# Interleaving the row-number scatters with the edge gathers on the GpSimd queue

A Trainium2 kernel in raw Bass, reviewed for correctness before it was run.

## The reference

~~~python
import numpy as np
import jax
import jax.numpy as jnp
def _softmax(x, axis=-1):
    return jax.nn.softmax(x, axis=axis)
def _gelu(x):
    return jax.nn.gelu(x, approximate=True)
def _silu(x):
    return jax.nn.silu(x)
def _sigmoid(x):
    return jax.nn.sigmoid(x)
def _layernorm(x, axis=-1, eps=1e-05):
    m = jnp.mean(x, axis=axis, keepdims=True)
    v = jnp.var(x, axis=axis, keepdims=True)
    return (x - m) / jnp.sqrt(v + eps)
def _scatter_add(tgt, idx, src, axis=0):
    return tgt.at[idx].add(src)
def _segment_sum(src, seg, n):
    return jax.ops.segment_sum(src, seg, n)
kernel_name = 'mk_gnn_preln_d1_gnn_r64_4a9130'
def setup_inputs(seed: int=0):
    np.random.seed(seed)
    _w = jnp.asarray
    def _rec_inputs():
        import jax
        import jax.numpy as jnp
        _gk = jax.random.key(seed)
        x = -0.0003713 + 1 * jax.random.normal(jax.random.fold_in(_gk, 1), (50000, 256), jnp.float32)
        src = jax.random.randint(jax.random.fold_in(_gk, 2), (12500,), 0, 50000, jnp.int32)
        dst = jnp.minimum((50000 * jax.random.uniform(jax.random.fold_in(_gk, 3), (12500,)) ** 2.0).astype(jnp.int32), 49999)
        _o = jnp.argsort(dst, stable=True)
        src = src[_o]
        dst = dst[_o]
        edge_type_2 = jax.random.randint(jax.random.fold_in(_gk, 12), (12500,), 0, 2, jnp.int32)
        edge_weight = jax.random.uniform(jax.random.fold_in(_gk, 13), (12500,), jnp.float32, 0.0, 0.999999)
        return (x, src, dst, edge_type_2, edge_weight)
    x, src, dst, edge_type_2, edge_weight = _rec_inputs()
    def _L0_gnn_setup():
        import jax, jax.numpy as jnp
        import numpy as np
        N, E = (50000, 12500)
        IN_CH, H, C = (256, 8, 32)
        HID = H * C
        T = 2
        FFN = 4 * HID
        EPS = 1e-05
        def _layernorm(h, g, b):
            mu = jnp.mean(h, axis=-1, keepdims=True)
            var = jnp.mean(jnp.square(h - mu), axis=-1, keepdims=True)
            return (h - mu) * jax.lax.rsqrt(var + EPS) * g + b
        def _gat_forward(x, edge_index, edge_type, edge_weight, W_src, W_dst, att_src, att_dst, bias, ln1_g, ln1_b, ln2_g, ln2_b, ffn_W1, ffn_b1, ffn_W2, ffn_b2):
            n = x.shape[0]
            loop = jnp.arange(n, dtype=edge_index.dtype)
            src = jnp.concatenate([edge_index[0], loop])
            dst = jnp.concatenate([edge_index[1], loop])
            etype = jnp.concatenate([edge_type, jnp.zeros((n,), edge_type.dtype)])
            ew = jnp.concatenate([edge_weight, jnp.ones((n,), edge_weight.dtype)])
            x_src = (x @ W_src.T).reshape(n, H, C)
            x_dst = (x @ W_dst.T).reshape(n, H, C)
            xs_j = x_src[src]
            xd_i = x_dst[dst]
            a_s = att_src[etype]
            a_d = att_dst[etype]
            alpha = jnp.sum(xs_j * a_s, axis=-1) + jnp.sum(xd_i * a_d, axis=-1)
            alpha = jnp.where(alpha >= 0, alpha, 0.2 * alpha)
            m = jax.lax.stop_gradient(jax.ops.segment_max(alpha, dst, num_segments=n))
            a = jnp.exp(alpha - m[dst])
            denom = jax.ops.segment_sum(a, dst, num_segments=n)
            a = a / denom[dst]
            a = a * ew[:, None]
            msg = xs_j * a[:, :, None]
            out = jax.ops.segment_sum(msg, dst, num_segments=n)
            out = out.reshape(n, H * C) + bias
            h = _layernorm(out + x, ln1_g, ln1_b)
            ff = jax.nn.gelu(h @ ffn_W1.T + ffn_b1, approximate=False) @ ffn_W2.T + ffn_b2
            return _layernorm(h + ff, ln2_g, ln2_b)
        key = jax.random.key(seed)
        ks = jax.random.split(key, 16)
        s_in = 1.0 / np.sqrt(IN_CH)
        s_h = 1.0 / np.sqrt(HID)
        return {'x': jax.random.normal(ks[0], (N, IN_CH), jnp.float32), 'edge_index': jax.random.randint(ks[1], (2, E), 0, N, jnp.int32), 'edge_type': jax.random.randint(ks[2], (E,), 0, T, jnp.int32), 'edge_weight': jax.random.uniform(ks[3], (E,), jnp.float32), 'W_src': jax.random.normal(ks[4], (H * C, IN_CH), jnp.float32) * s_in, 'W_dst': jax.random.normal(ks[5], (H * C, IN_CH), jnp.float32) * s_in, 'att_src': jax.random.normal(ks[6], (T, H, C), jnp.float32) * (1.0 / np.sqrt(C)), 'att_dst': jax.random.normal(ks[7], (T, H, C), jnp.float32) * (1.0 / np.sqrt(C)), 'bias': jnp.zeros((HID,), jnp.float32), 'ln1_g': jnp.ones((HID,), jnp.float32), 'ln1_b': jnp.zeros((HID,), jnp.float32), 'ln2_g': jnp.ones((HID,), jnp.float32), 'ln2_b': jnp.zeros((HID,), jnp.float32), 'ffn_W1': jax.random.normal(ks[8], (FFN, HID), jnp.float32) * s_h, 'ffn_b1': jnp.zeros((FFN,), jnp.float32), 'ffn_W2': jax.random.normal(ks[9], (HID, FFN), jnp.float32) * (1.0 / np.sqrt(FFN)), 'ffn_b2': jnp.zeros((HID,), jnp.float32)}
    _L0_gnn_all = _L0_gnn_setup()
    _L0_gnn_in = {k: v for k, v in _L0_gnn_all.items() if k in ('W_src', 'W_dst', 'att_src', 'att_dst', 'bias', 'ln1_g', 'ln1_b', 'ln2_g', 'ln2_b', 'ffn_W1', 'ffn_b1', 'ffn_W2', 'ffn_b2')}
    del _L0_gnn_all
    return {'x': x, 'src': src, 'dst': dst, 'edge_type_2': edge_type_2, 'edge_weight': edge_weight, 'L0_gnn_W_src': _L0_gnn_in['W_src'], 'L0_gnn_W_dst': _L0_gnn_in['W_dst'], 'L0_gnn_att_src': _L0_gnn_in['att_src'], 'L0_gnn_att_dst': _L0_gnn_in['att_dst'], 'L0_gnn_bias': _L0_gnn_in['bias'], 'L0_gnn_ln1_g': _L0_gnn_in['ln1_g'], 'L0_gnn_ln1_b': _L0_gnn_in['ln1_b'], 'L0_gnn_ln2_g': _L0_gnn_in['ln2_g'], 'L0_gnn_ln2_b': _L0_gnn_in['ln2_b'], 'L0_gnn_ffn_W1': _L0_gnn_in['ffn_W1'], 'L0_gnn_ffn_b1': _L0_gnn_in['ffn_b1'], 'L0_gnn_ffn_W2': _L0_gnn_in['ffn_W2'], 'L0_gnn_ffn_b2': _L0_gnn_in['ffn_b2']}
def reference(x, src, dst, edge_type_2, edge_weight, L0_gnn_W_src, L0_gnn_W_dst, L0_gnn_att_src, L0_gnn_att_dst, L0_gnn_bias, L0_gnn_ln1_g, L0_gnn_ln1_b, L0_gnn_ln2_g, L0_gnn_ln2_b, L0_gnn_ffn_W1, L0_gnn_ffn_b1, L0_gnn_ffn_W2, L0_gnn_ffn_b2):
    import jax
    import jax.numpy as jnp
    def _L0_gnn_ref(x, edge_index, edge_type, edge_weight, W_src, W_dst, att_src, att_dst, bias, ln1_g, ln1_b, ln2_g, ln2_b, ffn_W1, ffn_b1, ffn_W2, ffn_b2):
        import jax, jax.numpy as jnp
        import numpy as np
        N, E = (50000, 12500)
        IN_CH, H, C = (256, 8, 32)
        HID = H * C
        T = 2
        FFN = 4 * HID
        EPS = 1e-05
        def _layernorm(h, g, b):
            mu = jnp.mean(h, axis=-1, keepdims=True)
            var = jnp.mean(jnp.square(h - mu), axis=-1, keepdims=True)
            return (h - mu) * jax.lax.rsqrt(var + EPS) * g + b
        def _gat_forward(x, edge_index, edge_type, edge_weight, W_src, W_dst, att_src, att_dst, bias, ln1_g, ln1_b, ln2_g, ln2_b, ffn_W1, ffn_b1, ffn_W2, ffn_b2):
            n = x.shape[0]
            loop = jnp.arange(n, dtype=edge_index.dtype)
            src = jnp.concatenate([edge_index[0], loop])
            dst = jnp.concatenate([edge_index[1], loop])
            etype = jnp.concatenate([edge_type, jnp.zeros((n,), edge_type.dtype)])
            ew = jnp.concatenate([edge_weight, jnp.ones((n,), edge_weight.dtype)])
            x_src = (x @ W_src.T).reshape(n, H, C)
            x_dst = (x @ W_dst.T).reshape(n, H, C)
            xs_j = x_src[src]
            xd_i = x_dst[dst]
            a_s = att_src[etype]
            a_d = att_dst[etype]
            alpha = jnp.sum(xs_j * a_s, axis=-1) + jnp.sum(xd_i * a_d, axis=-1)
            alpha = jnp.where(alpha >= 0, alpha, 0.2 * alpha)
            m = jax.lax.stop_gradient(jax.ops.segment_max(alpha, dst, num_segments=n))
            a = jnp.exp(alpha - m[dst])
            denom = jax.ops.segment_sum(a, dst, num_segments=n)
            a = a / denom[dst]
            a = a * ew[:, None]
            msg = xs_j * a[:, :, None]
            out = jax.ops.segment_sum(msg, dst, num_segments=n)
            out = out.reshape(n, H * C) + bias
            h = _layernorm(out + x, ln1_g, ln1_b)
            ff = jax.nn.gelu(h @ ffn_W1.T + ffn_b1, approximate=False) @ ffn_W2.T + ffn_b2
            return _layernorm(h + ff, ln2_g, ln2_b)
        return _gat_forward(x, edge_index, edge_type, edge_weight, W_src, W_dst, att_src, att_dst, bias, ln1_g, ln1_b, ln2_g, ln2_b, ffn_W1, ffn_b1, ffn_W2, ffn_b2)
    edge_index = jnp.stack([src, dst])
    h = jnp.maximum(_layernorm(x, axis=-1), 0.0)
    x = x + _L0_gnn_ref(h, edge_index, edge_type_2, edge_weight, L0_gnn_W_src, L0_gnn_W_dst, L0_gnn_att_src, L0_gnn_att_dst, L0_gnn_bias, L0_gnn_ln1_g, L0_gnn_ln1_b, L0_gnn_ln2_g, L0_gnn_ln2_b, L0_gnn_ffn_W1, L0_gnn_ffn_b1, L0_gnn_ffn_W2, L0_gnn_ffn_b2)
    return x
_drawn_inputs = setup_inputs
def setup_inputs(seed=0):
    import zlib
    import numpy as np
    out = dict(_drawn_inputs(seed))
    spreads = {'L0_gnn_bias': (0.0, 0.1),
     'L0_gnn_ln1_g': (1.0, 0.2),
     'L0_gnn_ln1_b': (0.0, 0.1),
     'L0_gnn_ln2_g': (1.0, 0.2),
     'L0_gnn_ln2_b': (0.0, 0.1),
     'L0_gnn_ffn_b1': (0.0, 0.1),
     'L0_gnn_ffn_b2': (0.0, 0.1)}
    factors = {}
    for name, (base, spread) in spreads.items():
        noise = np.random.default_rng([zlib.crc32(name.encode()), seed]).standard_normal(out[name].shape)
        drawn = base * np.exp(spread * noise) if base else spread * noise
        out[name] = jnp.asarray(drawn.astype(out[name].dtype))
    for name, factor in factors.items():
        out[name] = (out[name] * factor).astype(out[name].dtype)
    return out
~~~

## The kernel before

This version passed the check below.

Parts that the change does not touch are left out, as marked.

~~~python
from contextlib import ExitStack
import numpy as np
import concourse.bass as bass
from concourse import mybir
F32 = mybir.dt.float32
F32R = mybir.dt.float32r
I32 = mybir.dt.int32
ALU = mybir.AluOpType
ACT = mybir.ActivationFunctionType
AX = mybir.AxisListType.X
P = 128
TG = 4
GR = TG * P
HEADS = 8
BLOCKS = P // HEADS
EPS = 1e-5
BIG = 1e30
class Step:
    def __init__(self, k, off, turn=2):
        self.k, self.off, self.turn = k, off, turn
    def __add__(self, d):
        return Step(self.k, self.off + d, self.turn)
    def __sub__(self, d):
        return Step(self.k, self.off - d, self.turn)
    @property
    def n(self):
        return self.turn * self.k + self.off
    def before(self, bufs):
        return (self.turn // bufs) * self.k + self.off // bufs
    @property
    def half(self):
        return self.before(2)
    @property
    def par(self):
        return self.off % 2
    def exists(self, count):
        return not isinstance(self.n, int) or 0 <= self.n < count
def chunks(j):
    return [Step(j.k, 2 * j.off + q, 2 * j.turn) for q in range(2)]
def wait_count(eng, sem, count):
    if not (isinstance(count, int) and count <= 0):
        eng.wait_ge(sem, count)
AB = 4
LAG = 2
XB = 4
RB = 4
MB = 4
SB = 19
SBN = 4
RO = 4
SPLITS = 9
NB = 4
TURN_AT = (1, 8)
RSTD_AT = (8, 20, 84)
STATS2_AT = 12
RELU2_AT = 26
def steps(eng, body, first, last, lo, hi, turn=2):
    for s in range(first, lo):
        body(Step(0, s, turn))
    if hi > lo:
        with eng.Fori(lo // turn, hi // turn) as k:
            for s in range(turn):
                body(Step(k, s, turn))
    for s in range(max(lo, hi), last):
        body(Step(0, s, turn))
def build(nc, x, ends_cols, next_cols, type_cols, weight_cols, dst_line, w_src_t, w_dst_t,
          att_src, att_dst, bias, g1, b1, g2, b2, g1_cols, b1_cols, w1_t, ffn_b1_cols, w2_t, ffn_b2, out):
    NROWS, D = x.shape
    NT = NROWS // P
    NG = NT // TG
    NCH = next_cols.shape[1]
    EP = NCH * P
    BW = EP // BLOCKS
    NPAIR = NCH // 2
    C = D // HEADS
    KC = D // P
    F = w1_t.shape[1]
    MF = F // P
    SC = 2 * HEADS
    WV = D + 2 * SC
    EMPTY = EP
    assert D == KC * P and NT % TG == 0 and NCH % 2 == 0 and NCH < P and EP % BLOCKS == 0 and NPAIR > RELU2_AT and NCH > RSTD_AT[2] and D == 2 * P
    sums = nc.dram_tensor("sums", (EP + P, D), F32, kind="Internal").ap()
    row_of = [nc.dram_tensor(f"row_of_{i}", (NROWS + P, 1), I32, kind="Internal").ap() for i in range(RB)]
    msgs = nc.dram_tensor("msgs", (EP, D), F32, kind="Internal").ap()
    line = nc.dram_tensor("line", (EP + 2, 1), I32, kind="Internal").ap()
    s_src = nc.dram_tensor("s_src", (EP, 1), I32, kind="Internal").ap()
    s_type = nc.dram_tensor("s_type", (EP, 1), I32, kind="Internal").ap()
    s_weight = nc.dram_tensor("s_weight", (EP, 1), I32, kind="Internal").ap()
    x_tiles = x.rearrange("(p t) d -> p t d", p=P)
    out_tiles = out.rearrange("(p t) d -> p t d", p=P)
    line_row = line.rearrange("e o -> o e")
    with ExitStack() as ctx:
        def sb(name, shape, dt=F32):
            return ctx.enter_context(nc.sbuf_tensor(name, shape, dt))
        def sem(name):
            return ctx.enter_context(nc.semaphore(name))
        proj = [sb(f"proj_{n}", [P, KC, WV], F32R) for n in ("hi", "lo")]
        lift = [sb(f"lift_{n}", [P, KC, D], F32R) for n in ("hi", "lo")]
        ffn1 = [sb(f"ffn1_{n}", [P, KC, F], F32R) for n in ("hi", "lo")]
        ffn2 = [sb(f"ffn2_{n}", [P, MF, D], F32R) for n in ("hi", "lo")]
        ident = sb("ident", [P, P])
        ones, eps, unread = (sb(name, [P, 1]) for name in ("ones", "eps", "unread"))
        rows = sb("rows", [P, 6, D])
        hidden_bias = sb("hidden_bias", [P, MF])
        minus_half = sb("minus_half", [P, 2 * TG])
        node_rows = sb("node_rows", [P, NT], I32)
        xt = [sb(f"xt_{n}", [P, KC, GR], F32R) for n in ("hi", "lo")]
        zt = [sb(f"zt_{n}", [P, 2, KC, GR], F32R) for n in ("hi", "lo")]
        act_hi = sb("act_hi", [P, AB, GR], F32R)
        act_lo = sb("act_lo", [P, AB, GR], F32R)
        xb = sb("xb", [P, XB, TG, D])
        h = sb("h", [P, 2, TG, D])
        stat = sb("stat", [P, TG, 6])
        mv = sb("mv", [P, 4, TG, 2])
        newton = sb("newton", [P, 4, TG])
        root = sb("root", [P, 4, TG])
        rstd = sb("rstd", [P, 4, TG])
        shift = sb("shift", [P, 4, TG])
        n_stat, n_mv = sb("n_stat", [P, TG, 6]), sb("n_mv", [P, TG, 2])
        n_var, n_mm = sb("n_var", [P, 2, TG]), sb("n_mm", [P, 2, TG])
        n_rstd, n_shift = sb("n_rstd", [P, 2, TG]), sb("n_shift", [P, 2, TG])
        ARENA = 23040
        arena = sb("arena", [P, ARENA])
        used = [0]
        def part(dims, dt=None):
            n = int(np.prod(dims))
            a = arena[:, used[0]:used[0] + n]
            used[0] += n
            assert used[0] <= ARENA
            if dt is not None:
                a = a.bitcast(dt)
            if len(dims) == 2:
                a = a.rearrange("p (a b) -> p a b", a=dims[0])
            if len(dims) == 3:
                a = a.rearrange("p (a b c) -> p a b c", a=dims[0], b=dims[1])
            return a
        edge_ends = part([NCH, 2], I32)
        src_i, dst_i = edge_ends[:, :, 0], edge_ends[:, :, 1]
        next_i, type_i = part([NCH], I32), part([NCH], I32)
        ew, type_1, type_0, last = (part([NCH]) for _ in range(4))
        dst_f = part([NCH + 1])
        target_f = part([NCH])
        records = part([NCH, 2], I32)
        target_i, place_i = records[:, :, 0], records[:, :, 1]
        trash, flag_f = part([1]), part([1])
        flag_i = part([1], I32)
        g1_col, b1_col = part([KC]), part([KC])
        upper, lower = part([NCH]), part([NCH])
        chunk_base, place_trash = part([1]), part([1])
        chunk_i, fix_pos = part([2], I32), part([1], I32)
        line_ch = part([P + 2], I32)
# ... lines 153 to 167 left out
        msg_late = arena[:, edges_end:edges_end + (SB - SBN) * 2 * D].rearrange("p (a b) -> p a b", b=D)
        assert edges_end + (SB - SBN) * 2 * D <= used[0]
        both = part([2 * NCH, HEADS])
        alpha, own = both[:, 0:NCH, :], both[:, NCH:2 * NCH, :]
# ... lines 172 to 175 left out
        rec_out = arena[:, records_at:records_at + 2 * RO * D].rearrange("p (a b) -> p a b", a=2 * RO)
        assert 2 * RO * D <= 2 * HEADS * P
        fix_ends = prob[:, 0:4, :].rearrange("p (a h) e -> p a (h e)", a=2)
        fix_rec = prob[:, 4:6, :].rearrange("p h e -> p (h e)")
        other_rows = prob[:, 6:2 * HEADS, :].rearrange("p h e -> p (h e)")[:, 0:(RB - 1) * NT].bitcast(I32).rearrange("p (b t) -> p b t", b=RB - 1)
        edge_p, own_p = prob[:, 0:HEADS, :], prob[:, HEADS:2 * HEADS, :]
        distance, eq = part([4, P]), part([4, P])
# ... lines 183 to 188 left out
        used[0] = edges_end
        all_dst, all_num = part([EP], I32), part([BW], I32)
        w1, w2, w_lift = part([KC, F]), part([MF, D]), part([KC, D])
        cmp_a = xb[:, 0, :, :].rearrange("p t d -> p (t d)")[:, 0:BW]
        cmp_b = xb[:, 1, :, :].rearrange("p t d -> p (t d)")[:, 0:BW]
        counts = h[:, 0, 0, 0:2 * BLOCKS]
        number_f = h[:, 0, 1, 0:NCH]
        rank_f = h[:, 0, 2, 0:NCH]
# ... lines 197 to 210 left out
        def pb(name):
            return ctx.enter_context(nc.psum_tensor(name, [P, 2, 512], F32))
# ... lines 213 to 240 left out
        x_in = [sem(f"x_in_{i}") for i in range(NB)]
        rows_stored = [sem(f"rows_stored_{i}") for i in range(RB)]
        gathered = [sem(f"gathered_{i}") for i in range(XB)]
        msg_loaded = [sem(f"msg_loaded_{i}") for i in range(SB)]
# ... lines 245 to 252 left out
        def load_ends(eng, c):
            eng.dma_start(fix_ends[c:NCH:2, :, :], sums[0:EP].rearrange("(j p c) d -> c j p d", p=P, c=2)[c][:, 0:P:P - 1, :]).then_inc(fix_in, 16)
        def node_buf(g):
            return (g.off + NPAIR) % NB
# ... lines 257 to 329 left out
        PAIR_LOOP = (NPAIR, NPAIR, XB)
        SUM_LOOP = (NPAIR, NPAIR, SB)
        NODE_LOOP = (NG, NG, 4)
        block = ctx.enter_context(nc.Block())
        @block.sync
        def _(sp):
# ... lines 336 to 350 left out
            sp.dma_start(sums[EMPTY:EMPTY + P, :], rows[:, 0, :]).then_inc(empty_stored, 16)
            for i in range(RB):
                sp.dma_start(row_of[i][0:NROWS, :].rearrange("(p t) o -> p (t o)", p=P), node_rows[:, :]).then_inc(rows_cleared, 16)
            sp.wait_ge(line_in, 16)
            sp.wait_ge(in_order, 1)
            sp.dma_start(line_ch[0:NCH, :], bass.AP(line.tensor, 0, [[P, NCH], [1, P + 2]])).then_inc(line_ch_in, 16)
            def load_nodes(g):
# ... lines 358 to 363 left out
                sp.dma_start(xb[:, b, :, :], x_tiles[:, bass.ds(TG * g.n, TG), :]).then_inc(x_in[b], 16)
            def pair(j):
                if not j.exists(NPAIR):
                    return
# ... lines 368 to 371 left out
                if 0 <= g < NB:
                    load_nodes(Step(0, g, 4))
            steps(sp, pair, 0, NPAIR, *PAIR_LOOP)
            def load_pair(j):
                if not j.exists(NPAIR):
# ... lines 377 to 386 left out
            def sum_pair(j):
                load_pair(j + SB - 1)
                if j.exists(NPAIR):
                    sp.wait_ge(rec_made, j.n + 1)
                    sp.dma_start(sums[0:EP].rearrange("(j p c) d -> j p c d", p=P, c=2)[j.n],
                                 rec_out[:, 2 * (j.off % RO):2 * (j.off % RO) + 2, :]).then_inc(agg_stored[j.off % RO], 16)
            steps(sp, sum_pair, 1 - SB, NPAIR, *SUM_LOOP)
            def nodes(i):
                g, o = i + 4, i - 1
# ... lines 396 to 401 left out
            load_ends(sp, 0)
            steps(sp, nodes, 0, NG + 1, *NODE_LOOP)
            sp.wait_ge(stored[0], 16 * ((NG + 1) // 2))
            if NG > 1:
                sp.wait_ge(stored[1], 16 * (NG // 2))
        @block.gpsimd
        def _(pool):
            pool.memset(ident[:, :], 0.0).then_inc(consts, 1)
            pool.memset(ones[:, :], 1.0).then_inc(consts, 1)
            pool.memset(eps[:, :], EPS).then_inc(consts, 1)
            pool.memset(minus_half[:, :], -0.5).then_inc(consts, 1)
            pool.memset(node_rows[:, :], EMPTY).then_inc(empty_set, 1)
            pool.iota(target_i, pattern=[[P, NCH]], base=0, channel_multiplier=1).then_inc(consts, 1)
            pool.iota(place_i.rearrange("p (j c) -> p j c", c=2), pattern=[[2 * P, NPAIR], [1, 2]], base=0, channel_multiplier=2).then_inc(consts, 1)
            pool.iota(chunk_i[:, 0:1], pattern=[[1, 1]], base=0, channel_multiplier=1).then_inc(consts, 1)
            pool.iota(chunk_i[:, 1:2], pattern=[[1, 1]], base=EP + 1, channel_multiplier=1).then_inc(consts, 1)
            pool.memset(bounds, 1.0).then_inc(consts, 1)
            pool.iota(flag_i, pattern=[[1, 1]], base=NROWS, channel_multiplier=1).then_inc(consts, 1)
            pool.wait_ge(consts, 10)
            pool.affine_select(out=ident[:, :], in_=ident[:, :], compare_op=ALU.not_equal, fill=1.0, base=0,
                               pattern=[[-1, P]], channel_multiplier=1).then_inc(consts, 1)
            pool.affine_select(out=upper, in_=bounds[:, 0, :], compare_op=ALU.is_gt, fill=0.0, base=0,
                               pattern=[[1, NCH]], channel_multiplier=-1).then_inc(consts, 1)
            pool.affine_select(out=lower, in_=bounds[:, 1, :], compare_op=ALU.is_gt, fill=0.0, base=0,
                               pattern=[[-1, NCH]], channel_multiplier=1).then_inc(consts, 1)
            pool.wait_ge(flag_done, 1)
            pool.wait_ge(line_in, 16)
            pool.wait_ge(cols_in, 16 * 4)
            disorder = pool.value_load(flag_i[0:1, 0:1], min_val=0, max_val=EP)
            with pool.If(disorder > 0):
                pool.wait_ge(weights_split, 2 * KC)
                pool.dma_start(all_dst, line_row[0:1, 1:EP + 1].to_broadcast([P, EP])).then_inc(all_in, 16)
                pool.iota(all_num, pattern=[[1, BW]], base=0, channel_multiplier=0).then_inc(num_ready, 1)
                pool.wait_ge(ranked, 2)
                pool.wait_ge(all_in, 16)
                pool.wait_ge(num_ready, 1)
                with pool.Fori(0, NCH) as c:
                    for n, a in enumerate((rank_i, rank1_i, src_i, dst_i, type_i, ew.bitcast(I32))):
                        pool.tensor_copy(moved[:, n:n + 1], a[:, bass.ds(c, 1)]).then_inc(moved_copied, 1)
                    pool.wait_ge(moved_copied, 6 * c + 6)
                    pool.sem_inc(pool_gate, 1)
                    for to, at, n in ((s_src, 0, 2), (line, 1, 3), (s_type, 0, 4), (s_weight, 0, 5)):
                        pool.indirect_dma_start(to, bass.IndirectOffsetOnAxis(ap=moved[:, at:at + 1], axis=0),
                                                moved[:, n:n + 1], None).then_inc(sorted_out, 16)
                    pool.wait_ge(sorted_out, 64 * c + 64)
                    pool.sem_inc(pool_gate, 1)
                for to, of in ((src_i, s_src), (dst_i, line[1:EP + 1]), (next_i, line[2:EP + 2]), (type_i, s_type),
                               (ew.bitcast(I32), s_weight)):
                    pool.dma_start(to, of.rearrange("(c p) o -> p (c o)", p=P), allow_slow_non_contiguous=True).then_inc(sorted_in, 16)
                pool.wait_ge(sorted_in, 16 * 5)
            pool.memset(flag_f, 0.0).then_inc(in_order, 1)
            def gather(j):
                if not j.exists(NPAIR):
                    return
                b = j.off % XB
                for t in range(TG):
                    wait_count(pool, h_ready, TG * (j.n - XB) + t + 1)
                    at = edge_ends[:, 2 * j.n + t % 2, 1 - t // 2:2 - t // 2]
                    pool.indirect_dma_start(xb[:, b, t, :], None, x,
                                            bass.IndirectOffsetOnAxis(ap=at, axis=0)).then_inc(gathered[b], 16)
            def place(c):
                if c.n in RSTD_AT:
                    input_rstd(Step(0, RSTD_AT.index(c.n), 4))
                b = c.off % RB
                wait_count(pool, rows_stored[b], 16 * c.before(RB))
                pool.sem_inc(pool_gate, 1)
                pool.indirect_dma_start(row_of[b], bass.IndirectOffsetOnAxis(ap=records[:, c.n, 0:1], axis=0),
                                        records[:, c.n, 1:2], None).then_inc(rows_stored[b], 16)
            def input_rstd(g):
                pool.wait_ge(n_prepared, 2 * g.n + 2)
                wait_count(pool, nh_ready, TG * (g.n - 1))
                pool.tensor_tensor(n_rstd[:, g.par, :], n_var[:, g.par, :], minus_half[:, 0:TG], ALU.pow).then_inc(n_pow, 1)
                pool.wait_ge(n_pow, g.n + 1)
                pool.tensor_tensor(n_shift[:, g.par, :], n_mm[:, g.par, :], n_rstd[:, g.par, :], ALU.mult).then_inc(n_scaled, 1)
            def pair(j):
                gather(j)
            pool.wait_ge(in_order, 1)
            steps(pool, pair, 0, NPAIR, *PAIR_LOOP)
            pool.wait_ge(target_ready, 1)
            pool.wait_ge(rows_cleared, 16 * RB)
            steps(pool, place, 0, NCH, NCH, NCH, RB)
            for i in range(RB):
                pool.wait_ge(rows_stored[i], 16 * ((NCH + RB - 1 - i) // RB))
            pool.wait_ge(rec_made, 1)
            for to, of in zip([node_rows[:, :]] + [other_rows[:, i, :] for i in range(RB - 1)], row_of):
                pool.dma_start(to, of[0:NROWS, :].rearrange("(p t) o -> p (t o)", p=P)).then_inc(node_rows_in, 16)
            def gather_records(g):
                wait_count(pool, rec_in[g.par], 64 * g.half)
                wait_count(pool, y_made, 2 * (g.n - 1))
                pool.sem_inc(pool_gate, 1)
                for t in range(TG):
                    at = node_rows[:, TG * g.n + t:TG * g.n + t + 1]
                    pool.indirect_dma_start(rec[:, g.par, t, :], None, sums,
                                            bass.IndirectOffsetOnAxis(ap=at, axis=0)).then_inc(rec_in[g.par], 16)
            def first_rstd(n):
                pool.wait_ge(y_prepared, 2 * n.n + 2)
                wait_count(pool, z_ready, n.n)
                pool.tensor_tensor(y_rstd, y_var, minus_half[:, 0:TG], ALU.pow).then_inc(y_pow, 1)
                pool.wait_ge(y_pow, n.n + 1)
                pool.tensor_tensor(y_shift, y_mm, y_rstd, ALU.mult).then_inc(y_scaled, 1)
            def second_rstd(o):
                pool.wait_ge(u_prepared, o.n + 1)
                pool.tensor_tensor(u_rstd, u_var, minus_half[:, 0:TG], ALU.pow).then_inc(u_scaled, 1)
            def input_residual(n):
                b = node_buf(n)
                pool.wait_ge(x_in[b], 16 * (n.before(NB) + 1))
                wait_count(pool, out_ready, n.n - NB + 1)
                pool.tensor_tensor(x_res[:, n.off % NB], xb[:, b, :, :], wide(rows[:, 4:5, :], [P, TG, D]), ALU.add).then_inc(x_res_ready, 1)
            def first_residual(n):
                pool.wait_ge(z_ready, n.n + 1)
                wait_count(pool, u_ready, 2 * (n.n - 1))
                pool.tensor_tensor(res[:, n.par], z, wide(rows[:, 1:2, :], [P, TG, D]), ALU.mult).then_inc(res_part, 1)
                pool.wait_ge(res_part, n.n + 1)
                pool.tensor_tensor(res[:, n.par], res[:, n.par], wide(rows[:, 2:3, :], [P, TG, D]), ALU.add).then_inc(res_ready, 1)
            def nodes(i):
                o, n, g = i - 1, i + 1, i + 3
                if n.exists(NG):
                    first_rstd(n)
                if n.exists(NG) and n.n > 0:
                    input_residual(n)
                if o.exists(NG):
                    second_rstd(o)
                if g.exists(NG):
                    gather_records(g)
                if o.exists(NG):
                    pool.wait_ge(out_ready, o.n + 1)
                if n.exists(NG):
                    first_residual(n)
                if g.exists(NG) and g.n > 2:
                    input_rstd(g)
            input_residual(Step(0, 0, 4))
            pool.wait_ge(fix_made, 1)
            pool.wait_ge(empty_stored, 16)
            pool.wait_ge(masks_made, 1)
            pool.indirect_dma_start(sums, bass.IndirectOffsetOnAxis(ap=fix_pos[0:NCH, :], axis=0), fix_rec[0:NCH, :], None).then_inc(fix_stored, 16)
            pool.wait_ge(node_rows_set, RB - 1)
            pool.wait_ge(fix_stored, 16)
            for g in range(2):
                gather_records(Step(0, g, 4))
            steps(pool, nodes, -1, NG + 1, *NODE_LOOP)
        @block.scalar
        def _(act):
            act.dma_start(w_src, w_src_t.rearrange("(k p) n -> p k n", p=P)).then_inc(weights_in, 16)
            act.dma_start(w_dst, w_dst_t.rearrange("(k p) n -> p k n", p=P)).then_inc(weights_in, 16)
            for n, a in enumerate((att_src[0:1], att_src[1:2], att_dst[0:1], att_dst[1:2])):
                act.dma_start(att[:, n, :], a.to_broadcast([P, D])).then_inc(weights_in, 16)
            act.wait_ge(consts, 13)
            act.wait_ge(weights_in, 16 * 6)
            for k in range(KC):
                act.copy(proj[0][:, k, 0:D], w_src[:, k, :]).then_inc(proj_hi_ready, 1)
            for k in range(KC):
                act.wait_ge(setup_step, 8 * k + 8)
                act.copy(proj[0][:, k, D:WV], proj_f[:, k, :]).then_inc(proj_hi_ready, 1)
            def ffn_hi():
# ... lines 556 to 560 left out
                act.copy(ffn2[0][:, :, :], w2).then_inc(proj_hi_ready, 1)
            def pair(j):
                src = ps_f if j.par == 0 else ps_a
                for t in range(TG):
                    if j.exists(NPAIR):
# ... lines 566 to 570 left out
                        if t == 3:
                            act.wait_ge(xs_done, TG * j.n + TG)
                            act.copy(src_sc[:, 2 * j.n:2 * j.n + 2, :], src[:, :, D:D + SC]).then_inc(xs_out, 1)
                    if t == 1 and (j + 1).exists(NPAIR):
                        front_hi(act, j + 1)
                    if t == 1 and j.n % 2 == 0 and (j + 2).exists(NPAIR):
                        front_root(act, j.n // 2 + 1)
                if (j + 2).exists(NPAIR):
                    front_relu(act, j + 2)
                if j.n == 2:
                    ffn_hi()
            steps(act, pair, -2, NPAIR, *PAIR_LOOP)
            def input_relu(a):
                act.wait_ge(n_scaled, a.n + 1)
# ... lines 585 to 590 left out
            for g in range(2):
                input_relu(Step(0, g, 4))
            act.wait_ge(diff_ready, 2)
            act.activation(prob[0:NCH], prob[0:NCH], ACT.Exp).then_inc(exp_ready, 1)
# ... lines 595 to 628 left out
            def nodes(i):
                n, a = i + 1, i + 2
                on, norm, front = i.exists(NG), n.exists(NG), a.exists(NG)
                for m in range(MF):
                    if m == 0 and front and a.n > 2:
                        input_relu(a)
                    if m == 2 and norm:
                        first_norm(n)
                    if on:
                        gelu(i, m)
                    if m == 2 and front and on:
                        input_hi(a)
                    if m == 4 and norm:
                        z_hi(n)
            def sum_pair(j):
                equals(j)
                if j.n - 1 in TURN_AT:
                    input_hi(Step(0, TURN_AT.index(j.n - 1), 4))
                if j.n == RELU2_AT:
                    input_relu(Step(0, 2, 4))
            act.wait_ge(masks_made, 1)
            steps(act, sum_pair, 0, NPAIR, *SUM_LOOP)
            records_stored(act)
            load_ends(act, 1)
            steps(act, nodes, -1, NG, *NODE_LOOP)
        @block.vector
        def _(dve):
# ... lines 656 to 695 left out
            link(dve.tensor_copy(dst_f[:, 1:NCH + 1], dst_i), flag_sum, 4)
            disorder = dve.value_load(flag_i[0:1, 0:1], min_val=0, max_val=EP)
            with dve.If(disorder > 0):
                dve.tensor_copy(number_f, target_i).then_inc(rank_step, 1)
                dve.wait_ge(all_in, 16)
                dve.wait_ge(num_ready, 1)
                with dve.Fori(0, NCH) as c:
                    ops = 3 * BLOCKS + 1
                    mine, num = dst_f[:, bass.ds(c + 1, 1)], number_f[:, bass.ds(c, 1)]
                    for q in range(BLOCKS):
                        at = slice(q * BW, (q + 1) * BW)
                        dve.wait_ge(rank_step, ops * c + 3 * q + 1)
# ... lines 708 to 711 left out
                        dve.scalar_tensor_tensor(out=cmp_a, in0=all_dst[:, at], scalar=mine, in1=cmp_b, op0=ALU.is_equal,
                                                 op1=ALU.mult, accum_out=counts[:, 2 * q + 1:2 * q + 2]).then_inc(rank_step, 1)
                    dve.wait_ge(rank_step, ops * c + 3 * BLOCKS + 1)
                    dve.tensor_reduce(rank_f[:, bass.ds(c, 1)], counts, AX, ALU.add).then_inc(rank_step, 1)
                dve.wait_ge(rank_step, (3 * BLOCKS + 1) * NCH + 1)
                dve.tensor_copy(rank_i, rank_f).then_inc(ranked, 1)
                dve.tensor_scalar(rank1_i, rank_f, 1.0, None, ALU.add).then_inc(ranked, 1)
# ... lines 719 to 737 left out
            def input_stats(g):
# ... lines 739 to 749 left out
                dve.tensor_scalar(n_mm[:, g.par, :], n_mv[:, :, 0], -1.0, None, ALU.mult).then_inc(n_prepared, 1)
            def pair(j):
                if (j + 3).exists(NPAIR):
                    dve.wait_ge(gathered[(j + 3).off % XB], 64 * ((j + 3).before(XB) + 1))
                    front_stats(dve, j + 3)
                if j.n == NPAIR - 2:
                    input_stats(Step(0, 0, 4))
                if (j + 1).exists(NPAIR):
                    front_lo(dve, j + 1)
                if j.n % 2 == 0 and (j + 2).exists(NPAIR):
                    front_rstd(dve, j.n // 2 + 1)
                if j.exists(NPAIR):
# ... lines 762 to 785 left out
            C = slice(0, NCH)
# ... lines 787 to 839 left out
            def scores(c0, c1):
# ... lines 841 to 847 left out
                step(dve.tensor_tensor(soft[:, at], soft[:, at], t1[:, at], ALU.mult))
                step(dve.scalar_tensor_tensor(out=own[:, at], in0=own[:, at], scalar=0.2, in1=own[:, at], op0=ALU.mult, op1=ALU.max))
                settle()
                step(dve.tensor_tensor(alpha[:, at], alpha[:, at], soft[:, at], ALU.add))
                settle()
                step(dve.scalar_tensor_tensor(out=alpha[:, at], in0=alpha[:, at], scalar=0.2, in1=alpha[:, at], op0=ALU.mult, op1=ALU.max))
                settle()
            stops = [*range(14, NPAIR - 4, 7), NPAIR - 3, NPAIR]
            score_ends = {to - (to == NPAIR): (2 * of, 2 * to) for of, to in zip([0] + stops, stops)}
            steps(dve, pair, -3, NPAIR, *PAIR_LOOP)
            dve.sem_inc(alpha_ready, 1)
            input_stats(Step(0, 1, 4))
            ticks = [0]
            def tick(ins):
# ... lines 862 to 864 left out
            C = slice(0, NCH)
# ... lines 866 to 872 left out
            dve.wait_ge(alpha_copied, 1)
            tick(dve.tensor_tensor(cand[C], cand[C], turned(ps_x), ALU.max))
            scan(scan_a, reset_f, cand, -BIG, ALU.add, ALU.max)
            scan(scan_b, reset_b, scan_a, -BIG, ALU.add, ALU.max, -1)
            dve.sem_inc(ends_ready, 1)
            dve.wait_ge(ends_turned, 1)
# ... lines 879 to 881 left out
            dve.wait_ge(scan_step, ticks[0])
            dve.tensor_tensor_scan(fin[0:HEADS, 1:NCH], fin_keep[0:HEADS, 1:NCH], fin_new[0:HEADS, 1:NCH], -BIG, ALU.add, ALU.max).then_inc(carry_ready, 1)
            flip = lambda a: a[0:HEADS, 0:NCH - 1][:, ::-1]
            dve.tensor_tensor_scan(flip(gin), flip(gin_keep), flip(gin_new), -BIG, ALU.add, ALU.max).then_inc(carry_ready, 1)
            dve.wait_ge(carry_turned, 1)
            tick(dve.tensor_copy(edge_max[C], ps_f[C, 1, 0:2 * HEADS].rearrange("p (a h) -> p a h", a=2)))
            for n, a in enumerate((not_first, not_last)):
                for hd in range(HEADS):
                    dve.scalar_tensor_tensor(out=scan_b[C, hd, :], in0=a[C], scalar=edge_max[C, n, hd:hd + 1], in1=scan_b[C, hd, :],
                                             op0=ALU.add, op1=ALU.max).then_inc(scan_step, 1)
                ticks[0] += HEADS
                dve.wait_ge(scan_step, ticks[0])
# ... lines 894 to 896 left out
            scan(scan_a, keep_f, edge_p, 0.0, ALU.mult, ALU.add)
            scan(scan_b, reset_b, scan_a, 0.0, ALU.add, ALU.max, -1)
            dve.sem_inc(sums_ready, 1)
            tick(dve.tensor_tensor(own_p[C], own_p[C], scan_b[C], ALU.add))
# ... lines 901 to 926 left out
            def sum_pair(j):
# ... lines 928 to 931 left out
                if j.n - 2 in TURN_AT:
                    input_lo(Step(0, TURN_AT.index(j.n - 2), 4))
                if j.n == STATS2_AT:
                    input_stats(Step(0, 2, 4))
            def lift_add(n):
                wait_count(dve, z_ready, n.n)
# ... lines 938 to 1001 left out
            def nodes(i):
# ... lines 1003 to 1014 left out
                if on:
                    act_rest(i, 2)
                if front and on:
                    input_lo(a)
                if back:
# ... lines 1020 to 1032 left out
                if on:
                    act_rest(i, 6)
                if g.exists(NG) and g.n > 2:
                    input_stats(g)
                if on:
                    act_rest(i, 7)
            steps(dve, sum_pair, 0, NPAIR + 1, *SUM_LOOP)
            dve.wait_ge(fix_in, 16 * 2)
            dve.tensor_tensor(fix_ends[C, 1, :], fix_ends[C, 1, :], rows[C, 0, :], ALU.subtract).then_inc(fix_step, 1)
            dve.wait_ge(node_rows_in, 16 * RB)
            for i in range(RB - 1):
                link(dve.tensor_tensor(node_rows[:, :], node_rows[:, :], other_rows[:, i, :], ALU.min), node_rows_set, i + 1)
            dve.wait_ge(fix_pe, 1)
            dve.tensor_tensor(fix_rec[C], ps_a[C, 0, 0:D], fix_ends[C, 0, :], ALU.add).then_inc(fix_made, 1)
            steps(dve, nodes, -1, NG + 1, *NODE_LOOP)
        @block.tensor
        def _(pe):
# ... lines 1050 to 1057 left out
            ins.then_inc(hidden_pe, 1)
            def pair(j):
                if j.n == 1:
                    pe.wait_ge(hidden_made, 1)
                for t in range(TG):
                    if j.exists(NPAIR):
                        front_project(pe, j, t, WV if t < 2 else D + SC)
                    if t == 1 and (j + 1).exists(NPAIR):
                        front_turn(pe, j + 1)
            pe.wait_ge(bounds_step, 1)
# ... lines 1068 to 1071 left out
            pe.wait_ge(bounds_step, 2)
            steps(pe, pair, -1, NPAIR, *PAIR_LOOP)
            pe.wait_ge(alpha_ready, 1)
            pe.wait_ge(xt_lo, KC * NPAIR)
# ... lines 1076 to 1100 left out
            def sum_pair(j):
# ... lines 1102 to 1111 left out
                if j.n in TURN_AT:
                    turn_input(Step(0, TURN_AT.index(j.n), 4))
                if j.n == TURN_AT[0] + 3:
                    for t in range(TG):
                        lift_tile(Step(0, 0, 4), t)
            def ffn1_piece(i, m):
                n = MF * i.n + m
# ... lines 1119 to 1128 left out
            def ffn2_piece(i, m):
# ... lines 1130 to 1132 left out
                for t in range(TG):
                    if m == 0 and t % 2 == 0:
                        wait_count(pe, u_ready, 2 * i.n - 1 + t // 2)
                    cols = slice(t * P, (t + 1) * P)
                    to = ps_a[:, t // 2, (t % 2) * D:(t % 2 + 1) * D]
                    pe.matmul(to, act_hi[:, m % AB, cols], ffn2[0][:, m, :], start=(m == 0 and t % 2 == 0), stop=False, skip_group_check=True)
                    pe.matmul(to, act_hi[:, m % AB, cols], ffn2[1][:, m, :], start=False, stop=False, skip_group_check=True)
                    ins = pe.matmul(to, act_lo[:, m % AB, cols], ffn2[0][:, m, :], start=False, stop=(m == MF - 1), skip_group_check=True)
# ... lines 1141 to 1148 left out
            def lift_tile(a, t):
# ... lines 1150 to 1155 left out
                for k in range(KC):
                    for b, c in ((0, 0), (0, 1), (1, 0)):
                        ins = pe.matmul(to, xt[b][:, k, t * P:(t + 1) * P], lift[c][:, k, :],
                                        start=(j == 0 and t % 2 == 0), stop=(j == 3 * KC - 1), skip_group_check=True)
                        j += 1
                ins.then_inc(lifted, 1)
# ... lines 1162 to 1168 left out
            def nodes(i):
                o, n, a = i - 1, i + 1, i + 2
                back, on, norm, front = o.exists(NG), i.exists(NG), n.exists(NG), a.exists(NG)
                for m in range(MF):
                    if on:
                        ffn1_piece(i, m)
                    if m == 4 and norm:
                        turn_z(n, front)
                    if m == 2 and front and on:
                        turn_input(a)
                    if m == 2 and front and not on:
                        for t in range(TG):
                            lift_tile(a, t)
                    if m < LAG and back:
                        ffn2_piece(o, MF - LAG + m)
                    if m >= LAG and on:
                        ffn2_piece(i, m - LAG)
                    if m in (5, 6) and front and on:
                        lift_tile(a, 2 * m - 10)
                        lift_tile(a, 2 * m - 9)
            pe.wait_ge(weights_split, SPLITS)
            steps(pe, sum_pair, -1, NPAIR, *SUM_LOOP)
            pe.wait_ge(fix_step, 1)
            pe.wait_ge(rec_made, NPAIR)
            pe.matmul(ps_a[0:NCH, 0, 0:D], up[0:NCH, :], fix_ends[0:NCH, 1, :], start=True, stop=True).then_inc(fix_pe, 1)
            steps(pe, nodes, -1, NG + 1, *NODE_LOOP)
def kernel(x, src, dst, edge_type_2, edge_weight, L0_gnn_W_src, L0_gnn_W_dst, L0_gnn_att_src, L0_gnn_att_dst,
           L0_gnn_bias, L0_gnn_ln1_g, L0_gnn_ln1_b, L0_gnn_ln2_g, L0_gnn_ln2_b, L0_gnn_ffn_W1, L0_gnn_ffn_b1,
# ... lines 1197 to 1236 left out
    args = {k: nc.dram_tensor(f"in_{k}", v.shape, mybir.dt.from_np(v.dtype), kind="ExternalInput").ap()
            for k, v in put.items()}
    out = nc.dram_tensor("out_0", (rows, d), F32, kind="ExternalOutput").ap()
# ... lines 1240 to 1243 left out
~~~

## The change

GpSimd scatters 98 chunks of row numbers into the four `row_of` tables. Until now all of them ran after the 49 gather pairs. The change issues the first 23 scatters (`PLACE_AT`, every second pair from 4 to 48) between gathers, so that they use time in which the queue waits for `h_ready`. The pair loop is split at pair 4, so the waits for `target_ready` and `rows_cleared` come before the first scatter. The remaining 75 scatters keep their old place, and `RSTD_AT` moves into that tail.

~~~diff
--- before.py
+++ after.py
@@ -50,9 +50,10 @@
 RO = 4
 SPLITS = 9
 NB = 4
 TURN_AT = (1, 8)
-RSTD_AT = (8, 20, 84)
+PLACE_AT = range(4, 49, 2)
+RSTD_AT = (len(PLACE_AT) + 8, len(PLACE_AT) + 18, len(PLACE_AT) + 50)
 STATS2_AT = 12
 RELU2_AT = 26
 def steps(eng, body, first, last, lo, hi, turn=2):
     for s in range(first, lo):
@@ -78,9 +79,9 @@
     MF = F // P
     SC = 2 * HEADS
     WV = D + 2 * SC
     EMPTY = EP
-    assert D == KC * P and NT % TG == 0 and NCH % 2 == 0 and NCH < P and EP % BLOCKS == 0 and NPAIR > RELU2_AT and NCH > RSTD_AT[2] and D == 2 * P
+    assert D == KC * P and NT % TG == 0 and NCH % 2 == 0 and NCH < P and EP % BLOCKS == 0 and NPAIR > max(RELU2_AT, PLACE_AT[-1]) and NCH > RSTD_AT[2] and D == 2 * P
     sums = nc.dram_tensor("sums", (EP + P, D), F32, kind="Internal").ap()
     row_of = [nc.dram_tensor(f"row_of_{i}", (NROWS + P, 1), I32, kind="Internal").ap() for i in range(RB)]
     msgs = nc.dram_tensor("msgs", (EP, D), F32, kind="Internal").ap()
     line = nc.dram_tensor("line", (EP + 2, 1), I32, kind="Internal").ap()
@@ -474,13 +475,16 @@
                 pool.wait_ge(n_pow, g.n + 1)
                 pool.tensor_tensor(n_shift[:, g.par, :], n_mm[:, g.par, :], n_rstd[:, g.par, :], ALU.mult).then_inc(n_scaled, 1)
             def pair(j):
                 gather(j)
+                if j.n in PLACE_AT:
+                    place(Step(0, PLACE_AT.index(j.n), NCH))
             pool.wait_ge(in_order, 1)
-            steps(pool, pair, 0, NPAIR, *PAIR_LOOP)
+            steps(pool, pair, 0, PLACE_AT[0], *PAIR_LOOP)
             pool.wait_ge(target_ready, 1)
             pool.wait_ge(rows_cleared, 16 * RB)
-            steps(pool, place, 0, NCH, NCH, NCH, RB)
+            steps(pool, pair, PLACE_AT[0], NPAIR, *PAIR_LOOP)
+            steps(pool, place, len(PLACE_AT), NCH, NCH, NCH, RB)
             for i in range(RB):
                 pool.wait_ge(rows_stored[i], 16 * ((NCH + RB - 1 - i) // RB))
             pool.wait_ge(rec_made, 1)
             for to, of in zip([node_rows[:, :]] + [other_rows[:, i, :] for i in range(RB - 1)], row_of):
~~~

## The check

The check is the build for the chip, then a run in the instruction-level simulator with its race detector on. The run must end, and the outputs must be finite and agree with the reference within bounds. The ways it can end:

A. it passes
B. a data race: two accesses to the same memory (SBUF, PSUM or DRAM) that nothing orders, a PSUM bank conflict among them
C. a semaphore race: a wait that different increments can meet, or an increment or clear that is not ordered with a wait and can change what the wait sees
D. deadlock or hang: instructions wait on each other for ever, whether the build finds the cycle, the simulator stops, or the run times out
E. NaN or inf turns up in an output or on the way
F. wrong values: finite, but they differ from the reference by more than the check allows
G. a read of memory that was never written or still holds another tile's data, or an access out of bounds
H. the build refuses the kernel: no space, an operand or instruction that the hardware rules do not allow, or a check of the builder such as low-precision accumulation
I. the chip stops the program with an error

## The review, before the run

**Trip counts, the least trusted place.** `steps` is declared `steps(eng, body, first, last, lo, hi, turn=2)`. Its head loop is `for s in range(first, lo)`; `last` bounds only the tail, `range(max(lo, hi), last)`. `PAIR_LOOP = (NPAIR, NPAIR, XB)`, and 12500 edges give NCH = 98 and NPAIR = 49.

- The call `steps(pool, pair, 0, PLACE_AT[0], *PAIR_LOOP)` has first=0, last=4, lo=hi=49. The head is `range(0, 49)` and the tail `range(49, 4)` is empty. It runs all 49 pairs, not four.
- The second call, `steps(pool, pair, PLACE_AT[0], NPAIR, *PAIR_LOOP)`, runs `range(4, 49)`. Pairs 4 to 48 are therefore gathered twice, and scatters 0 to 22 are issued twice.

**row_of (DRAM).** SP clears it with `sp.dma_start(row_of[i][0:NROWS, :]...)`, which increments `rows_cleared`. In the first pass `place(0)` runs at pair 4, ahead of `pool.wait_ge(rows_cleared, 16 * RB)`. `place` itself waits only on `rows_stored[b]`, with count 0 for the first four. No other visible wait orders the clear before this scatter, so two writes to `row_of[0]` are unordered.

**records.** `pool.wait_ge(target_ready, 1)` also comes after the first pass. The `h_ready` waits may imply it if the targets are finished before DVE's pair loop; those lines are not shown. SP's clearing DMAs themselves signal only `rows_cleared`.

**xb.** Back-pressure is `wait_count(pool, h_ready, TG * (j.n - XB) + t + 1)`. Pair 48, t=3, needs 4·44+4 = 180. The second pass asks for 1 up to 180, all already met. Its 180 gathers go out without back-pressure.

Buffers 1, 2, 3 and 0 may still hold pairs 45 to 48, whose consumption nothing has confirmed. Gather(4) overwrites `xb[:, 0]` while pair 48's gather may be in flight or its rows still being read. SP's `load_nodes` also writes these buffers, for the node phase. These are write/write and write/read races.

**gathered.** Buffer 0 should receive 13·64 = 832; it now receives 25·64 = 1600. DVE's wait for pair 48 (`64 * 13`) can be met partly by second-pass increments. The Trainium skill's DMA page warns that transfers in flight on one semaphore can fill each other's count, and that one queue does not order their writes.

**rows_stored.** 121 scatters run instead of 98. `rows_stored[0]` gets 25+6 = 31 increments of 16, and its final wait is for 25 (400). That wait can pass with six scatters outstanding, so the read-back into `node_rows` is unprotected too. Place(24) waits for 96, which the first pass alone supplies.

**Deadlock.** Every second-pass wait is already met or is met by earlier work. Surplus increments only release waits early, so no hang is expected.

**Checked and sound.**
- `PLACE_AT` has 23 entries, its last is 48, and 49 > 48 holds.
- `RSTD_AT` = (31, 41, 73) lies inside the 23–97 tail and is below NCH.
- `Step(0, idx, NCH)` has k=0, so `before(RB)` is `off // 4`, the same as with turn RB.
- The tail call `steps(pool, place, len(PLACE_AT), NCH, NCH, NCH, RB)` runs 23 to 97, because there lo equals last.
- Shapes, dtypes and allocation are unchanged, so the build has nothing new to refuse.

**Numerics.** Repeated scatters write the same values. Overwritten `xb` rows would give finite wrong messages, but the race detector should speak first. The earliest event is the unguarded scatter against the clear; the `xb` overwrites follow even if that one were missed.

Chances: A 2%, B 81%, C 9%, D 2%, E 1%, F 3%, G 1%, H 1%, I 0%.

Forecast: B.

## The result

The version failed with a data race.

~~~text
RaceCondition: Single-core race (core 0)
WRITE(xb) without proper synchronization with prior op WRITE(xb) that updates gathered_0 to 784, but this WRITE only waited on gathered_0 >= 768. Both are SDMA packets (numbered per (queue, engine) ring, over the whole run, in the order their producers registered them): prior is packets on SWDGE queue 0 (qPoolDynamic) engines 0,1,2,3,4,5,6,7,8,9,10,11,12,13,14,15 (#214 on engine 0); current is packets on SWDGE queue 0 (qPoolDynamic) engines 0,1,2,3,4,5,6,7,8,9,10,11,12,13,14,15 (#219 on engine 0): same ring (engine 0), but no packet from #214 up to (not including) #219 carries DMB or WB, and a [cut]
Prior Instruction I-1937 :  PL DMACopy out=[dt.float32@xb_set:[[4096, 128], [1, 256]]] in=[dt.float32@in_x_set:[[256, 50176], [1, 256]], dt.int32@arena_set+193:[[23040, 128], [1, 1]], R[Pool_last_index_1935]] queue=qPoolDynamic mode=Copy oob_is_err=True cce_op=AluOpType.bypass single_packet=False ant_dge_precooked=False  update:S[gathered_0]+=16
Current Instruction I-1960 :  PL DMACopy out=[dt.float32@xb_set:[[4096, 128], [1, 256]]] in=[dt.float32@in_x_set:[[256, 50176], [1, 256]], dt.int32@arena_set+17:[[23040, 128], [1, 1]], R[Pool_last_index_1958]] queue=qPoolDynamic mode=Copy oob_is_err=True cce_op=AluOpType.bypass single_packet=False ant_dge_precooked=False  update:S[gathered_0]+=16
~~~

## The repair

A later version passed the same check. Against the failing version:

~~~diff
--- before.py
+++ after.py
@@ -470,25 +470,25 @@
                                         records[:, c.n, 1:2], None).then_inc(rows_stored[b], 16)
             def input_rstd(g):
                 pool.wait_ge(n_prepared, 2 * g.n + 2)
                 wait_count(pool, nh_ready, TG * (g.n - 1))
                 pool.tensor_tensor(n_rstd[:, g.par, :], n_var[:, g.par, :], minus_half[:, 0:TG], ALU.pow).then_inc(n_pow, 1)
                 pool.wait_ge(n_pow, g.n + 1)
                 pool.tensor_tensor(n_shift[:, g.par, :], n_mm[:, g.par, :], n_rstd[:, g.par, :], ALU.mult).then_inc(n_scaled, 1)
             def pair(j):
                 gather(j)
+                if j.n == PLACE_AT[0]:
+                    pool.wait_ge(target_ready, 1)
+                    pool.wait_ge(rows_cleared, 16 * RB)
                 if j.n in PLACE_AT:
                     place(Step(0, PLACE_AT.index(j.n), NCH))
             pool.wait_ge(in_order, 1)
-            steps(pool, pair, 0, PLACE_AT[0], *PAIR_LOOP)
-            pool.wait_ge(target_ready, 1)
-            pool.wait_ge(rows_cleared, 16 * RB)
-            steps(pool, pair, PLACE_AT[0], NPAIR, *PAIR_LOOP)
+            steps(pool, pair, 0, NPAIR, *PAIR_LOOP)
             steps(pool, place, len(PLACE_AT), NCH, NCH, NCH, RB)
             for i in range(RB):
                 pool.wait_ge(rows_stored[i], 16 * ((NCH + RB - 1 - i) // RB))
             pool.wait_ge(rec_made, 1)
             for to, of in zip([node_rows[:, :]] + [other_rows[:, i, :] for i in range(RB - 1)], row_of):
                 pool.dma_start(to, of[0:NROWS, :].rearrange("(p t) o -> p (t o)", p=P)).then_inc(node_rows_in, 16)
             def gather_records(g):
                 wait_count(pool, rec_in[g.par], 64 * g.half)
                 wait_count(pool, y_made, 2 * (g.n - 1))
~~~

## Which parts matter

Each of these was run through the same check:

- only the part of the repair at lines 479 to 479 (from `if j.n in PLACE_AT:`) of the failing version: failed with a data race, as before
- only the part of the repair at lines 482 to 485 (from `steps(pool, pair, 0, PLACE_AT[0], *PAIR_LOOP)`) of the failing version: passed the check

## Why

The fault is in the two calls that were meant to split the GpSimd pair loop:

`steps(pool, pair, 0, PLACE_AT[0], *PAIR_LOOP)`
`steps(pool, pair, PLACE_AT[0], NPAIR, *PAIR_LOOP)`

In `steps` the head loop is `for s in range(first, lo)`, and `last` bounds only the tail `range(max(lo, hi), last)`. `PAIR_LOOP` supplies lo = hi = NPAIR = 49. The first call therefore runs `range(0, 49)`, all 49 pairs, and its tail `range(49, 4)` is empty. The second call runs `range(4, 49)`, so pairs 4 to 48 are gathered again and scatters 0 to 22 are issued again.

The tool text can be counted out against this. `edge_ends` is the first part of the arena, so chunk c, column q lies at offset 2c + q.

- The prior instruction reads `arena_set+193` = 2·96 + 1. That is chunk 96, column 1: pair 48, t = 0.
- The current instruction reads `arena_set+17` = 2·8 + 1. That is chunk 8, column 1: pair 4, t = 0.

Both write `xb[:, 0, 0, :]`, since 48 and 4 are both 0 modulo XB.

The semaphore values agree. Buffer 0 serves pairs 0, 4, …, 44, which is 12 pairs of 64 = 768. Pair 48's first gather raises it to 784. The last back-pressure wait of the first pass asks for `h_ready` of 4·44 + 4 = 180, which covers pairs up to 44. DVE consumes pair 44 after waiting for 64·12 = 768, which fits the message's "only waited on gathered_0 >= 768". The repeated pair 4 asks only for `h_ready` of 0 + 0 + 1 = 1, so nothing makes it wait for pair 48's gather to land or be read.

The packet numbers fit as well, if each gather and scatter is one packet and numbering starts at 0. Before pair 48 there are 48·4 gathers and 22 scatters, 214 in all. The whole first pass is 196 + 23 = 219. So #219 is the first gather of the second pass.

The repair replaces both calls with `steps(pool, pair, 0, NPAIR, *PAIR_LOOP)`, so each pair runs once. The runs of parts decide here. Lines 482 to 485 alone passed; line 479's part alone failed as before. The single call cures the fault, because the surplus gathers and scatters no longer exist.

The part at line 479 puts the waits on `target_ready` and `rows_cleared` in front of the first scatter. The check does not need them: the passing run of lines 482 to 485 has neither wait anywhere on GpSimd. `PLACE_AT`, `RSTD_AT` and the assert stay as they were.

The evidence does not settle what orders the clear of `row_of` before the first scatter when those waits are absent, or whether the detector simply does not object. It also does not show the other effects of the second pass, such as the surplus on `rows_stored`, because the run stopped at `xb`.

Another repair would keep two calls and give the first `PLACE_AT[0]` as its lo and hi (not run).

## On a chip

Yes, it could do harm: the Trainium skill's page on DMA bandwidth and descriptors says that a shared queue or engine does not order two DMAs' writes, and the code lets pair 4's rows overwrite `xb[:, 0]` before pair 48's rows have been confirmed landed or read. Consumers of the last pairs could then compute with wrong rows, depending on timing. This rests on that page and the code; no chip run is shown.

## The review in hindsight

The review was right in letter and cause. The deciding step was reading `steps` instead of trusting the call's look: "`last` bounds only the tail", then putting in lo = hi = 49 and finding "It runs all 49 pairs, not four." Its sentence "Gather(4) overwrites `xb[:, 0]` while pair 48's gather may be in flight" describes the reported pair of instructions exactly.

One flaw is real. It ranked another place first: "The earliest event is the unguarded scatter against the clear". The tool named `xb`, and the run of lines 482 to 485 alone, with neither `rows_cleared` nor `target_ready` waited for on GpSimd, passed. The step "No other visible wait orders the clear before this scatter, so two writes to `row_of[0]` are unordered" drew a certainty from visible lines alone. It should have stayed a suspicion, since much of the SP and DVE code is left out.

## What to carry to other kernels

When a loop helper takes both a trip range and separate loop bounds, put the numbers into its own `range` calls at every changed call; a split loop must cover each trip exactly once. On a semaphore that is only counted up, a repeated trip asks for back-pressure counts that its engine has already waited for, so those waits guard nothing new. Compare total increments per semaphore with the last wait: a surplus that the plan does not explain can mean that trips run twice. Being on one DMA queue does not order two writes to the same buffer.
